# A change to a kernel

A Trainium2 kernel in Tile. Each change is traced through the code before it is run; then its result is given, and at the end why.

## The inputs

From the reference program:

~~~python
kernel_name = 'mk_decoder_postln_d2_seqx_r8_5637a0'
~~~

The reference program's inputs, by name, type and shape:

~~~text
x: float32 [32, 64, 128]
ctx_1024: float32 [32, 64, 128]
mask_BxS2_bf1: bool [32, 64]
L0_attn_Wq: float32 [128, 128]
L0_attn_bq: float32 [128]
L0_attn_Wk: float32 [128, 128]
L0_attn_bk: float32 [128]
L0_attn_Wv: float32 [128, 128]
L0_attn_bv: float32 [128]
L0_xattn_Wq: float32 [128, 128]
L0_xattn_bq: float32 [128]
L0_xattn_Wk: float32 [128, 128]
L0_xattn_bk: float32 [128]
L0_xattn_Wv: float32 [128, 128]
L0_xattn_bv: float32 [128]
L0_xattn_Wo: float32 [128, 128]
L0_xattn_bo: float32 [128]
L0_ffn_Wq: float32 [128, 128]
L0_ffn_bq: float32 [128]
L0_ffn_Wk: float32 [128, 128]
L0_ffn_bk: float32 [128]
L0_ffn_Wv: float32 [128, 128]
L0_ffn_bv: float32 [128]
L0_ffn_Wo: float32 [128, 128]
L0_ffn_bo: float32 [128]
L0_ffn_Wg: float32 [128, 8]
L0_ffn_bg: float32 [8]
L0_ffn_W1: float32 [8, 128, 512]
L0_ffn_b1: float32 [8, 512]
L0_ffn_W2: float32 [8, 512, 128]
L0_ffn_b2: float32 [8, 128]
L1_attn_w_qkv: float32 [128, 384]
L1_attn_b_qkv: float32 [384]
L1_attn_w_out: float32 [128, 128]
L1_attn_b_out: float32 [128]
L1_xattn_Wq: float32 [128, 128]
L1_xattn_bq: float32 [128]
L1_xattn_Wk: float32 [128, 128]
L1_xattn_bk: float32 [128]
L1_xattn_Wv: float32 [128, 128]
L1_xattn_bv: float32 [128]
L1_xattn_Wo: float32 [128, 128]
L1_xattn_bo: float32 [128]
L1_xattn_g0: float32 [128]
L1_xattn_b0: float32 [128]
L1_xattn_g1: float32 [128]
L1_xattn_b1: float32 [128]
L1_ffn_router_w: float32 [8, 128]
L1_ffn_w_gate: float32 [8, 256, 128]
L1_ffn_w_up: float32 [8, 256, 128]
L1_ffn_w_down: float32 [8, 128, 256]
~~~

## The kernel

This version passes the check below. Parts that the changes do not touch are left out, as marked.

~~~python
from contextlib import ExitStack
from heapq import heappush, heappop
import numpy as np
import concourse.bass as bass
import concourse.tile as tile
from concourse import mybir
from concourse.masks import make_identity
F32 = mybir.dt.float32
F16 = mybir.dt.float16
I32 = mybir.dt.int32
U8 = mybir.dt.uint8
AF = mybir.ActivationFunctionType
OP = mybir.AluOpType
AX = mybir.AxisListType
PSUM = bass.MemoryType.PSUM
DRAM = bass.MemoryType.DRAM
P = 128
NU = 8
T = 256
NT = 2
NB = 4
S = 64
WS = 16.0
E = 8
# ... lines 25 to 30 left out
CST = [len(COLS), S, 5, 1, 2 * 8, 32]
CST = [(sum(CST[:i]), sum(CST[:i + 1])) for i in range(len(CST))]
# ... lines 33 to 44 left out
    def __init__(s, kind, phys=None, place=None):
        s.kind, s.phys, s.place, s.left, s.end, s.w, s.r = kind, phys, place, 0, 0.0, [], []
class View:
# ... lines 48 to 58 left out
    rearrange, unsqueeze, to_broadcast, bitcast, partition_broadcast = map(
# ... lines 60 to 65 left out
    def region(s):
        b, pitch = mybir.dt.size(s.proto.dtype), s.buf.kind.pitch
        r0, lo = divmod(s.proto.offset * b, pitch)
        r1, hi = r0 + 1, lo + b
        for st, n in s.proto.ap:
# ... lines 71 to 80 left out
    def __init__(s, name, tiles, space, reserve=0):
        s.name, s.tiles, s.space, s.reserve = name, tiles, space, reserve
        s.free = list(range(len(tiles)))
        s.first = {}
        s.low = len(tiles)
        s.pitch = prod(tiles[0].shape[1:]) * mybir.dt.size(tiles[0].dtype)
class Node:
    __slots__ = ("calls", "engines", "pred", "succ", "bufs", "tag", "level", "wait", "ready", "start", "end", "seq", "floor")
class Engine:
# ... lines 90 to 95 left out
    def call(s, m, *a, **k):
        return s.name, m, a, k
class Plan:
# ... lines 99 to 101 left out
        s.nodes, s.kinds, s.tag, s.after, s.floor = [], {}, None, (), -1e9
    def kind(s, name, tiles, space="SB", reserve=0):
        s.kinds[name] = Kind(name, tiles, space, reserve)
    def new(s, kind, shape=None, dt=None):
        k = s.kinds[kind]
        v = View(Buf(k), k.tiles[0])
        if shape is None:
            return v
        if dt is not None and dt != v.dtype:
            v = v.bitcast(dt)
        v = v[:shape[0], :prod(shape[1:])]
        if len(shape) > 2:
            names = "abcdef"[:len(shape) - 1]
            v = v.rearrange("p (%s) -> p %s" % (" ".join(names), " ".join(names)), **dict(zip(names, shape[1:])))
        return v
    def fixed(s, tile_, space="SB"):
        b = Buf(Kind("fixed", [tile_], space), tile_)
        return View(b, tile_)
# ... lines 120 to 126 left out
    def record(s, calls, out=None, ins=None):
        e, m, a, k = calls[0]
        if out is None:
            o = k["out"] if "out" in k else a[0]
            out = [o]
            ins = [v for v in list(a) + list(k.values()) if isinstance(v, View) and v is not o]
        last = s.nodes[-1] if s.nodes else None
        merge = (e == "PE" and last is not None and last.engines[0][0] == "PE" and last.tag == s.tag
                 and last.calls[0][-1][2][0].buf is out[0].buf and last.engines[0][1] < 900)
        d = [(c[0],) + cost(*c) for c in calls]
        if merge:
            n = last
            n.calls[0].append(calls[0])
            n.engines = [("PE", n.engines[0][1] + d[0][1], n.engines[0][2] + d[0][1])]
        else:
            n = Node()
            n.calls, n.engines, n.pred, n.succ, n.bufs, n.tag = [[c] for c in calls], d, {}, [], {}, s.tag
            n.seq, n.floor = len(s.nodes), s.floor
            s.nodes.append(n)
        n.pred.update(dict.fromkeys(s.after))
        for vs, w in ((ins, False), (out, True)):
            for v in vs:
                if isinstance(v, View):
                    s.access(n, v.buf, v.region(), w)
        return n
# ... lines 152 to 165 left out
    def take(s, *views):
        n = s.nodes[-1]
        for v in views:
            if v.buf not in n.bufs:
                n.bufs[v.buf] = None
                v.buf.left += 1
    def plan(s, weight, cross=120.0, price={}, ahead=1.0):
# ... lines 173 to 198 left out
        heap = {e: [] for e in s.hw}
        events, pend, done = [0.0], [], []
        for n in s.nodes:
            if not n.wait:
# ... lines 203 to 209 stand in the diff
                stuck = [n for e in heap for _, _, n in heap[e] if n.seq not in placed]
                raise RuntimeError("no buffers left: free %s, wanted %s" % (
# ... lines 212 to 217 stand in the diff
                _, _, n = heappop(pend)
                for x in n.engines:
                    heappush(heap[x[0]], (-n.level, n.seq, n))
            while release and release[0][0] <= now + 1e-6:
                _, kn, i = heappop(release)
                s.kinds[kn].free.append(i)
            for e in free:
# ... lines 225 to 228 left out
                while h and len(skipped) < 40:
# ... lines 230 to 235 left out
                    if len(n.engines) > 1:
                        t_ = min(max(now, free[y[0]]) + y[1] * price.get(y[0], 1.0)
                                 + (0.0 if y[0] == e else ahead * sum(z[2].engines[0][1] for z in heap[y[0]] if z[0] < x[0] and len(z[2].engines) == 1))
# ... lines 239 to 241 left out
                    need = {}
                    for b in n.bufs:
                        if b.phys is None:
                            need[b.kind] = need.get(b.kind, 0) + 1
# ... lines 246 to 252 stand in the diff
                for x in skipped:
                    heappush(h, x)
                if hit is None:
                    continue
                n, (_, busy, full) = hit
# ... lines 258 to 264 left out
                elif e == "ACT":
                    f = next(q for q in n.calls if q[0][0] == e)[0][2][2]
                    if f in (AF.Exp, AF.Gelu) and f != table:
                        table = f
                        busy, full = busy + 1283.0, full + 1283.0
                elif e == "PE":
                    busy, full = clock(now, busy), full - busy
# ... lines 272 to 308 left out
        return max(n.end for n in done)
    def emit(s, mark=None):
# ... lines 311 to 319 left out
def cost(e, m, a, k):
# ... lines 321 to 324 left out
    src = k.get("in0", k.get("in_", a[1] if len(a) > 1 and isinstance(a[1], View) else o))
# ... lines 326 to 340 left out
    if e == "ACT":
        t = (51.0 if psum else 94.0) + 0.833 * n + 93.0 * sum(isinstance(k.get(q), View) for q in ("scale", "bias"))
# ... lines 343 to 345 left out
    if e == "DVE":
        fast = not psum and (m in ("tensor_copy", "tensor_scalar", "memset") or
                             m == "tensor_tensor" and all(k[q].dtype == F16 for q in ("in0", "in1")))
        t = 69.0 + (0.52 if fast else 1.042) * n + 61.0 * sum(isinstance(k.get(q), View) for q in ("scalar", "scalar1", "scalar2"))
        return t, t + 20.0
    if m == "memset":
# ... lines 352 to 359 stand in the diff
    const = ctx.enter_context(tc.tile_pool(name="const", bufs=1))
    psum = ctx.enter_context(tc.tile_pool(name="psum", bufs=1, space=PSUM))
    dram = ctx.enter_context(tc.tile_pool(name="dram", bufs=1, space=DRAM))
    def tiles(name, n, shape, dt, pool=const):
        return [pool.tile(shape, dt, name=f"{name}{i}", tag=f"{name}{i}") for i in range(int(n))]
    def fix(name, shape, dt=F32):
        return pl.fixed(tiles(name, 1, shape, dt)[0])
    pl.kind("ps", tiles("ps", 8, [P, 512], F32, psum), bass.MemoryType.PSUM, int(rp))
    pl.kind("t", tiles("t", nt, [P, 32], F32), reserve=8)
    pl.kind("h", tiles("h", nh, [P, 128], F32), reserve=1)
# ... lines 370 to 387 stand in the diff
        return v.unsqueeze(2).to_broadcast([v.shape[0], v.shape[1], n])
    def brow(r):
        return r.unsqueeze(1).to_broadcast([P, NT, r.shape[1]])
    def tok():
        return pl.new("a", [P, NT, P])
    def small(n=E, dt=None):
        return pl.new("t", [P, NT, n] if n else [P, NT], dt)
    def halves():
        t = pl.new("a", [P, 2, T], F16)
        return t[:, 0], t[:, 1]
    def mm3(o, l, r, start=True, stop=True):
        te.matmul(o, lhsT=l[0], rhs=r[0], start=start, stop=False)
        te.matmul(o, lhsT=l[0], rhs=r[1], start=False, stop=False)
        te.matmul(o, lhsT=l[1], rhs=r[0], start=False, stop=stop)
# ... lines 402 to 405 left out
    def split(x, hi, lo):
        copy(hi, x)
        tt(lo, x, hi, OP.subtract)
    def split_ps(x, hi, lo):
        copy(hi, x)
        ve.tensor_tensor(out=lo, in0=x, in1=hi, op=OP.subtract)
    pl.tag = "setup"
    ident = fix("ident", [P, P])
    pl.floor = 3e5
    pl.record([("POOL", "custom", (lambda e, i: make_identity(nc, i), ident), dict(busy=400.0, full=500.0))], [ident], [])
    pl.floor = -1e9
    cst = fix("cst", [P, NCST])
    sy.dma_start(cst, a["cst"])
    cols, rope, rb_, padc, g32, b1c = (cst[:, i:j] for i, j in CST)
    g32 = g32.rearrange("p (a e) -> p a e", a=2)
    nrow = len(ROWS) * P + E
# ... lines 422 to 431 stand in the diff
    ve.tensor_scalar(out=cols16, in0=cols, scalar1=WS, scalar2=None, op0=OP.mult)
    col = {n: cols16[:, i:i + 1] for i, n in enumerate(COLS)}
    whi = fix("whi", [P, len(SMALL), P], F16)
    wlo = fix("wlo", [P, len(SMALL), P], F16)
    W = {n: (whi[:, i, :], wlo[:, i, :]) for i, n in enumerate(SMALL)}
    W["f0_vo"] = (whi[:, 8, :], wlo[:, 8, :])
    def share(k, n):
        count = {"i": 0}
        def f():
            i = count["i"]
# ... lines 442 to 448 stand in the diff
            split(src, hi, lo)
            return
        pl.record([se.call("activation", hi, src, AF.Identity, scale=WS),
                   ve.call("tensor_scalar", out=hi, in0=src, scalar1=WS, scalar2=None, op0=OP.mult)])
        ve.scalar_tensor_tensor(out=lo, in0=src, scalar=WS, in1=hi, op0=OP.mult, op1=OP.subtract)
    def stage(lo_, hi_):
        st = pl.new("b", [P, hi_ - lo_, P])
        sy.dma_start(st, a["small"][:, lo_:hi_, :])
        return st
    rot16 = fix("rot16", [P, 2])
    ve.scalar_tensor_tensor(out=rot16, in0=rb_[:, 2:4], scalar=rb_[:, 4:5], in1=rb_[:, 0:2], op0=OP.mult, op1=OP.add)
    ve.tensor_scalar(out=rot16, in0=rot16, scalar1=WS, scalar2=None, op0=OP.mult)
    w3 = stage(0, 3)
    for i in (0, 1):
        w2 = w3[:, i, :].rearrange("p (c two) -> p c two", two=2)
        tmp = pl.new("h", [P, P])
        t2 = tmp.rearrange("p (c two) -> p c two", two=2)
        ve.tensor_tensor(out=t2[:, :, 0:1], in0=w2[:, :, 0:1], in1=w2[:, :, 1:2], op=OP.subtract)
        ve.tensor_tensor(out=t2[:, :, 1:2], in0=w2[:, :, 1:2], in1=w2[:, :, 0:1], op=OP.add)
# ... lines 468 to 473 left out
    ps = pl.new("ps")
# ... lines 475 to 478 left out
    ps = pl.new("ps")
    te.matmul(ps[:, :P], lhsT=bvb, rhs=wvo[:, 1, :], start=True, stop=True)
    ve.tensor_tensor(out=bvo, in0=ps[:, :P], in1=row["f0_bo"], op=OP.add)
# ... lines 482 to 487 left out
    sy.dma_start(bd32[64:128], a["wo_bd"])
    for b2 in (0, 1):
        h = slice(64 * b2, 64 * b2 + 64)
        for l in (0, 1):
            split_w(bdhi[h, l, :, b2, :], bdlo[h, l, :, b2, :], bd32[h, l, :, :])
    ghi = fix("ghi", [P, 2, E], F16)
    glo = fix("glo", [P, 2, E], F16)
    split_w(ghi, glo, g32)
    b2bd = fix("b2bd", [NT * E, NT, P])
    ge.memset(b2bd, 0.0)
# ... lines 498 to 529 stand in the diff
            sy.dma_start(pl.physical(k, i)[:, 24:].rearrange("j r g t -> j r (g t)"), a["pad"])
    for i in range(len(pl.kinds["s"].tiles)):
        pl.floor = 2.2e5 - 2e4 * i
        ge.memset(pl.physical("s", i), 0.0)
    for i in range(len(pl.kinds["q"].tiles)):
        pl.floor = 2e5 - 2e4 * i
        Q = pl.physical("q", i)
        ge.memset(Q, 0.0)
        ve.tensor_copy(Q[96:].rearrange("p g b j q -> p (g b j q)"), padc[96:].to_broadcast([32, 16 * T]))
    for i in range(len(pl.kinds["kv"].tiles)):
        pl.floor = 2e5 - 2e4 * i
# ... lines 541 to 547 stand in the diff
    rcode = fix("rcode", [P, NT, E])
    for e in range(E):
        ve.memset(rcode[:, :, e:e + 1], float(E - e))
# ... lines 551 to 553 left out
    zero1 = fix("zero1", [P, P])
    ve.memset(zero1, 0.0)
    ones = fix("ones", [P, P], F16)
    ve.memset(ones, 1.0)
    def kslot(b):
        return ((b & 1) << 1) | (b >> 1)
    def transpose_split(x, pairs=False, o=None):
        ps = pl.new("ps")
        for t in range(NT):
            o_ = ps[:, t * P:(t + 1) * P]
            if pairs:
                o_ = ps[:, :T].rearrange("p (u b q) -> p b u q", u=2, b=2)[:, t]
            te.transpose(o_, x[:, t, :], ident)
        hi, lo = o or halves()
# ... lines 568 to 570 left out
        ps = pl.new("ps")
        mm3(ps[:, :T], W[w], xt)
        return ps[:, :T]
    def proj_tm(xt, w):
        ps = pl.new("ps")
        for t in range(NT):
            ts = slice(t * P, (t + 1) * P)
            mm3(ps[:, ts], [v[:, ts] for v in xt], W[w])
        return ps
    def layernorm(y, res):
        st = small(6)
# ... lines 582 to 585 left out
        vv = small(0)
        ve.tensor_scalar(out=vv, in0=mv[:, :, 1], scalar1=1e-5, scalar2=None, op0=OP.add)
        rs = small(0)
        ge.tensor_tensor(out=rs, in0=vv, in1=negh, op=OP.pow)
# ... lines 590 to 602 left out
    def single_head(x, qk, xt, wv, bias, scale, y):
        psv = proj_tm(xt, wv)
        v32 = tok()
        ve.scalar_tensor_tensor(out=v32, in0=r4(psv), scalar=1.0 / WS, in1=brow(bias), op0=OP.mult, op1=OP.add)
        ps = pl.new("ps")
# ... lines 608 to 614 left out
        ve.tensor_reduce(out=mx, in_=s4, axis=AX.X, op=OP.max)
        d = pl.new("h", [P, NT, S])
        ve.tensor_tensor(out=d, in0=s4, in1=bc(mx, S), op=OP.subtract)
# ... lines 618 to 622 left out
        ve.tensor_reduce(out=ssum, in_=pb_, axis=AX.X, op=OP.add)
# ... lines 624 to 636 left out
    def bias_add(o, ps, b):
        pl.record([se.call("activation", o, ps, AF.Identity, bias=b),
                   ve.call("tensor_scalar", out=o, in0=ps, scalar1=b, scalar2=None, op0=OP.add)])
    def fm_qk(xt, bias, w, mask=None):
        ps = proj_fm(w, xt)
        x32 = pl.new("a", [P, T])
        if mask is None:
            bias_add(x32, ps, col[bias])
        else:
            ve.scalar_tensor_tensor(out=x32, in0=ps, scalar=col[bias], in1=mask, op0=OP.add, op1=OP.mult)
        hi, lo = halves()
# ... lines 648 to 660 stand in the diff
            sy.dma_start(dk.rearrange("j r g t -> j (r g) t")[:, 32 * p:32 * p + 32], v)
        if fill:
            sy.dma_start(dk[3, 30:31], fill.unsqueeze(1).to_broadcast([1, 4, T]))
        sy.dma_start(KS.rearrange("p g t -> p (g t)"), dk.rearrange("j r g t -> (j r) (g t)"))
    def mha(q, KS, V, qpairs):
# ... lines 666 to 674 stand in the diff
            bk = kslot(b) if not qpairs else b
            bs = slice(bk * S, (bk + 1) * S)
            for hp in range(8):
                g, jj = divmod(hp, 2)
                te.matmul(ps[:, hp * S:(hp + 1) * S],
                          lhsT=Q[:127, g, b, 2 * jj:2 * jj + 2, :].rearrange("p j q -> p (j q)"),
# ... lines 681 to 683 left out
        ps = pl.new("ps")
# ... lines 685 to 690 left out
        for pi in range(2):
            pso, banks = None, (pl.new("ps"), pl.new("ps"))
            for gg in range(2):
                ps = banks[gg]
                pso = pso or ps
                for g2 in range(2):
                    g = 2 * gg + g2
                    for b2 in (0, 1):
                        bk = 2 * pi + b2
                        b = bk if qpairs else pi + 2 * b2
# ... lines 701 to 721 stand in the diff
            for j in (0, 1):
                h = slice(64 * j, 64 * j + 64)
                ve.reciprocal(rc[h], o5[h, :, :, j, 8])
                ve.tensor_tensor(out=ot[h].rearrange("p b h d -> p h b d"), in0=o5[h, :, :, j, 0:8],
                                 in1=rc[h].unsqueeze(3).to_broadcast([64, 8, 2, 8]), op=OP.mult)
            ps = pl.new("ps")
            te.transpose(ps[:, :P], ot.rearrange("p b h d -> p (b h d)"), ident)
            pis = slice(pi * P, (pi + 1) * P)
            split_ps(ps[:, :P], oh[:, 0, pis], oh[:, 1, pis])
        return oh[:, 0], oh[:, 1]
    def mha_out(o, wh, wl):
        ps = pl.new("ps")
        seq = []
        for j in range(2):
            seq.append((o[0], wh, j))
            if wl is not None:
                seq.append((o[0], wl, j))
            seq.append((o[1], wh, j))
        for n, (l, w, j) in enumerate(seq):
            for u in range(2):
                te.matmul(ps[64 * u:64 * u + 64, :T], lhsT=l[:, u * P + j * S:u * P + j * S + S],
                          rhs=w[:, j, :, :].rearrange("p b n -> p (b n)"),
                          start=n == 0, stop=n == len(seq) - 1)
        return ps
    def ffn0(xt, acc, gt):
# ... lines 747 to 790 stand in the diff
            y = tok()
            for t in range(NT):
                se.activation(y[:, t, :], psy[:, t * P:(t + 1) * P], AF.Identity, scale=w[:, t])
            tt(acc, y, src, OP.add)
            return
        for t in range(NT):
            ve.scalar_tensor_tensor(out=acc[:, t, :], in0=psy[:, t * P:(t + 1) * P], scalar=w[:, t], in1=src[:, t, :],
                                    op0=OP.mult, op1=OP.add)
# ... lines 799 to 824 stand in the diff
            wt = pl.new("w")
            sy.dma_start(wt.rearrange("p a d -> p (a d)"), wdr[e * P:(e + 1) * P])
            psy = expert1(xt, (wt, wt))
            weigh(acc, psy, dw[:, :, e:e + 1], acc if e else x)
    def gates(xt, acc):
        ps = pl.new("ps")
        for t in range(NT):
            mm3(ps[:, t * E:(t + 1) * E], [v[:, t * P:(t + 1) * P] for v in xt], (ghi[:, 0, :], glo[:, 0, :]))
        lg = small()
        ve.scalar_tensor_tensor(out=lg, in0=ps[:, :NT * E].rearrange("p (t e) -> p t e", t=NT),
                                scalar=1.0 / WS, in1=brow(bg_row), op0=OP.mult, op1=OP.add)
        gm = small(0)
        ve.tensor_reduce(out=gm, in_=lg, axis=AX.X, op=OP.max)
        gx = small()
        ve.tensor_tensor(out=gx, in0=lg, in1=bc(gm, E), op=OP.subtract)
        se.activation(gx, gx, AF.Exp)
        gs = small(0)
        ve.tensor_reduce(out=gs, in_=gx, axis=AX.X, op=OP.add)
# ... lines 843 to 845 left out
        ve.scalar_tensor_tensor(out=gt, in0=gx, scalar=1.0 / (WS * WS), in1=bc(gr, E), op0=OP.mult, op1=OP.mult)
        ps = pl.new("ps")
# ... lines 848 to 850 left out
        ps = pl.new("ps")
        te.matmul(ps[:, :T], lhsT=gT, rhs=b2bd.rearrange("p t n -> p (t n)"), start=True, stop=True)
        ve.tensor_tensor(out=acc, in0=r4(ps), in1=acc, op=OP.add)
        return gt
    def router(xt):
        ps = pl.new("ps")
# ... lines 857 to 859 left out
        ve.tensor_scalar(out=lg, in0=ps[:, :NT * E].rearrange("p (t e) -> p t e", t=NT), scalar1=1.0 / WS,
                         scalar2=None, op0=OP.mult)
        ab = small()
        ve.scalar_tensor_tensor(out=ab, in0=lg, scalar=-1.0, in1=lg, op0=OP.mult, op1=OP.max)
        oh2 = pl.new("t", [P, 2, NT, E])
        mul2 = pl.new("t", [P, 2, NT])
        src = lg
        for r in (0, 1):
# ... lines 868 to 885 left out
            ve.tensor_tensor(out=rk, in0=src, in1=bc(m, E), op=OP.is_equal)
# ... lines 887 to 889 left out
            ve.tensor_tensor(out=oh2[:, r], in0=rk, in1=bc(rm, E), op=OP.is_equal)
            if not r:
                src = small()
                ve.scalar_tensor_tensor(out=src, in0=oh2[:, 0], scalar=-3.0e38, in1=lg, op0=OP.mult, op1=OP.add)
        return oh2, mul2
# ... lines 895 to 901 stand in the diff
    def store(c, x):
        sy.dma_start(out[c * T:(c + 1) * T].rearrange("(t p) d -> p t d", p=P), x)
    class Group:
        def __init__(s, i, us):
            s.us, n = list(us), len(us)
# ... lines 907 to 916 left out
            s.yi = fix(f"gY{i}", [P, n, 2, NT], I32)
            s.x = [None] * n
        def clear(s):
            m = s.rows // (4 * P)
            for q in range(4):
                sy.dma_start(s.xs[q * m * P:(q + 1) * m * P].rearrange("(p a) d -> p a d", p=P),
                             zero1.unsqueeze(1).to_broadcast([P, m, P]))
            sy.dma_start(s.xs[s.rows:], zero1)
        def enter(s, c, x, oh, mul):
# ... lines 926 to 932 stand in the diff
                g = NT * u + t
                for k in range(g + 1):
                    te.matmul(ps[:, t * E:(t + 1) * E], lhsT=tri if k == g else ones, rhs=s.A[:, k],
                              start=k == 0, stop=k == g)
            ct = pl.new("t", [P, 2, NT, E])
            for k in (0, 1):
                ve.tensor_tensor(out=ct[:, k], in0=ps[:, :NT * E].rearrange("p (t e) -> p t e", t=NT),
                                 in1=oh[:, k], op=OP.mult)
            ve.tensor_reduce(out=s.C[:, u], in_=ct, axis=AX.X, op=OP.add)
# ... lines 942 to 952 left out
        def run(s):
# ... lines 954 to 989 left out
            def load(e, o, src, i, top):
                r = e.value_load(i, min_val=0, max_val=top)
                e.dma_start(o, src[bass.ds(r, P), :])
            for j in range(nt_ // 2):
                wts = []
                xin = tok()
                for t in range(NT):
                    i = 2 * j + t
                    wt = pl.new("w")
                    for o, src, q, top, full in ((wt.rearrange("p a d -> p (a d)"), wdr, 0, (E - 1) * P, 1092.0),
                                                 (xin[:, t, :], s.xs, 1, s.rows, 182.0)):
                        ix = li[0:1, q, i:i + 1]
                        pl.record([("SP", "custom", (load, o, src, ix, top), dict(busy=1080.0, full=full))], [o], [src, ix])
                    wts.append(wt)
                xt = transpose_split(xin)
                psy = expert1(xt, wts)
                yo = tok()
                copy(yo, r4(psy))
                sy.dma_start(s.yb[2 * j * P:(2 * j + 2) * P].rearrange("(t p) d -> p t d", p=P), yo)
            for u, c in enumerate(s.us):
                acc = s.x[u]
                for k in (0, 1):
                    y = tok()
                    for t in range(NT):
                        ix = s.yi[:, u, k, t:t + 1]
                        pl.record([("POOL", "custom", (lambda e, o, yb, i: e.indirect_dma_start(
                            o, None, yb, bass.IndirectOffsetOnAxis(ap=i, axis=0)), y[:, t, :], s.yb, ix),
                            dict(busy=1060.0, full=3000.0))], [y[:, t, :]], [s.yb, ix])
                        ve.scalar_tensor_tensor(out=acc[:, t, :], in0=y[:, t, :], scalar=s.w[:, u, k, t:t + 1],
                                                in1=acc[:, t, :], op0=OP.mult, op1=OP.add)
                store(c, layernorm(acc, tok()))
# ... lines 1021 to 1031 stand in the diff
        ct = transpose_split(cx, pairs=True, o=(ct[:, 0], ct[:, 1]))
        xt = transpose_split(x)
        qk = pl.new("b", [P, 2, T])
        for i, n in enumerate(("a0_q", "a0_k")):
            ps = proj_fm(n, xt)
            ve.scalar_tensor_tensor(out=qk[:, i].rearrange("p (b s) -> p b s", b=NB),
                                    in0=ps.rearrange("p (b s) -> p b s", b=NB), scalar=rot16[:, i:i + 1],
                                    in1=rope.unsqueeze(1).to_broadcast([P, NB, S]), op0=OP.add, op1=OP.mult)
        y = tok()
        single_head(x, qk, xt, "a0_v", row["a0_bv"], 0.125, y)
        x = layernorm(y, tok())
# ... lines 1043 to 1049 stand in the diff
        keys(KS, fm_qk(ct, "x0_bk", "x0_k", mf), mrow)
        values(V, ct, "x0_v", 1.0 / WS, row["x0_bv"])
        xt = transpose_split(x)
        q = fm_qk(xt, "x0_bq", "x0_q")
        xb = add_row(x, row["x0_bo"])
        o = mha(q, KS, V, False)
        pl.after, pl.tag = (pl.nodes[-1],), "setup"
        for f in later.get(c, ()):
            f()
        pl.after, pl.tag = (), c
        ps = mha_out(o, bdhi[:, 0], bdlo[:, 0])
        y = tok()
        ve.scalar_tensor_tensor(out=y, in0=r4(ps), scalar=1.0 / WS, in1=xb, op0=OP.mult, op1=OP.add)
# ... lines 1063 to 1065 left out
        xt = transpose_split(x)
# ... lines 1067 to 1073 left out
        xt = transpose_split(x2)
# ... lines 1075 to 1079 left out
        xt = transpose_split(x, pairs=True)
        KS, V = kv_views(pl.new("kv"))
# ... lines 1082 to 1086 left out
        gate = pl.nodes[-1]
        ps = mha_out(o, bdhi[:, 1], bdlo[:, 1])
        y = tok()
        ve.scalar_tensor_tensor(out=y, in0=r4(ps), scalar=1.0 / WS, in1=xb, op0=OP.mult, op1=OP.add)
# ... lines 1091 to 1093 left out
        pl.after = (gate,)
        KS, V = kv_views(pl.new("kv"))
# ... lines 1096 to 1098 left out
        pl.after = ()
        xt = transpose_split(x)
        q = fm_qk(xt, "x1_bq", "x1_q")
        ps = proj_tm(xt, "x1_qn")
        xb = tok()
        ve.scalar_tensor_tensor(out=xb, in0=r4(ps), scalar=1.0 / WS, in1=brow(row["x1_bq"]), op0=OP.mult, op1=OP.add)
        ps = mha_out(mha(q, KS, V, False), sel, None)
        y = tok()
        ve.tensor_tensor(out=y, in0=r4(ps), in1=xb, op=OP.add)
        o1 = ln_affine(y, "x1_g0", "x1_b0")
        xt = transpose_split(o1)
        ps = proj_tm(xt, "x1_o")
        z = tok()
        ve.scalar_tensor_tensor(out=z, in0=r4(ps), scalar=1.0 / WS, in1=brow(row["x1_bo"]), op0=OP.mult, op1=OP.add)
# ... lines 1113 to 1119 left out
        xt = transpose_split(x)
        oh2, mul2 = router(xt)
# ... lines 1122 to 1126 left out
        pl.after = (pl.nodes[-1],)
        ffn1(xt, x, acc, dw)
        pl.after = ()
        store(c, layernorm(acc, tok()))
    group = [Group(i, us) for i, us in enumerate(groups)] if upto > 4 else []
    later = {0: [lambda e=e: prepare(e) for e in range(E)]}
    for g in group:
        later.setdefault(g.us[0], []).append(g.clear)
    for c in range(NU):
        pl.tag = c
        unit(c)
# ... lines 1138 to 1146 stand in the diff
    pl.emit(mark)
def rope_table():
    pos = np.arange(S, dtype=np.float32)
    inv = np.float32(10000.0) ** (np.arange(0, 64, 2, dtype=np.float32) / np.float32(64))
    rad = pos[:, None] / inv
    sc = np.stack((np.sin(rad), np.cos(rad)), axis=-1).reshape(S, -1)
    return np.repeat(sc, 2, axis=-1).astype(np.float32)
def layout(i):
    A = lambda n: np.asarray(i[n])
# ... lines 1156 to 1173 left out
    b1 = A("L0_ffn_b1").reshape(32, 128).T
    qb, kb = colv["a0_bq"], colv["a0_bk"]
    swap = np.arange(128) ^ 1
    def bd(w):
        return w.reshape(8, 2, 8, 128).transpose(0, 2, 1, 3).reshape(64, 2, 128)
    sel = np.zeros((2, 8, 8, 2, 2, 128), np.float16)
    for b2 in range(2):
        for hp in range(8):
            for d in range(8):
                for j in range(2):
                    sel[b2, hp, d, j, b2, (2 * hp + j) * 8 + d] = 1.0
    padc = np.zeros((128, 1), np.float32)
# ... lines 1186 to 1193 stand in the diff
    gate = A("L1_ffn_w_gate").transpose(2, 0, 1).reshape(128, 8, 2, 128)
    up = A("L1_ffn_w_up").transpose(2, 0, 1).reshape(128, 8, 2, 128)
    r = {
        "x": A("x").reshape(2048, 128), "ctx": A("ctx_1024").reshape(2048, 128),
        "mask": A("mask_BxS2_bf1").reshape(8, 2, 2, 64).transpose(0, 2, 1, 3).reshape(2048).view(np.uint8),
        "small": np.stack([small[n] for n in SMALL], 1),
        "cst": np.concatenate([np.stack([colv[n] for n in COLS], 1), rope_table().T / np.float32(WS), rotb, padc,
# ... lines 1201 to 1212 stand in the diff
def kernel(**inputs):
    import concourse.bacc as bacc
    from concourse.bass_utils import run_bass_kernel_spmd
    arr = layout(inputs)
    nc = bacc.Bacc("TRN2", target_bir_lowering=False, num_devices=1)
    aps = {k: nc.dram_tensor(f"in_{k}_dram", v.shape, mybir.dt.from_np(v.dtype), kind="ExternalInput").ap()
           for k, v in arr.items()}
    out = nc.dram_tensor("out_0_dram", (2048, 128), F32, kind="ExternalOutput").ap()
    with tile.TileContext(nc) as tc, tc.manual_schedule(), ExitStack() as ctx:
# ... lines 1222 to 1224 left out
~~~

## The check

Each version is built for the chip and then run in the instruction-level simulator with its race detector on. The run must end, and the outputs must be finite and agree with the reference within bounds. A version can fail by a data race, a semaphore race, a deadlock, NaN or inf, wrong values, a read of memory that it has not written, or a refusal by the build. The simulator fills memory that was never written with NaN and refuses most reads of bytes that still belong to an earlier tile. Tile gives a tile its slot at its first write; tiles of one tag take their slots in the order in which the code first writes them, while other ready work may be reordered; a deadlock over slots is found when the kernel is built. The race detector takes semaphore waits and drains, with what follows from them, as order. Queue order serves between TensorE's matmuls and transposes, except in the row-tile case below; on another engine it does not order a compute instruction's write after an earlier compute instruction's read, whatever the distance. It also counts as data races, when nothing orders them, two engines on one PSUM bank and 32-partition quadrant, reads included; two matmuls from different row tiles of one tiling mode into one bank and quadrant; and two Pool instructions in which different Q7 cores both read or both write the same 16 partitions, the cores being counted from each operand's start partition. A wait on an engine's compute instruction covers its earlier compute instructions. Most reads of SBUF or PSUM bytes last written under another tensor's name are refused, padding included.

## Change 1, to the kernel above

~~~diff
--- before.py
+++ after.py
@@ -203,7 +203,7 @@
                 heappush(pend, (0.0, n.seq, n))
         release = []
         oldest = min(left, key=lambda t: (t == "setup", order[t]))
-        todo = len(s.nodes)
+        todo, rounds = len(s.nodes), 0
         placed = set()
         while todo:
             if not events:
@@ -212,6 +212,9 @@
                     {k: len(v.free) for k, v in s.kinds.items()},
                     sorted({(str(n.tag), n.calls[0][0][:2], " ".join(b.kind.name for b in n.bufs if b.phys is None)) for n in stuck})))
             now = heappop(events)
+            rounds += 1
+            if rounds > 10 * len(s.nodes):
+                raise RuntimeError("no end")
             while events and events[0] <= now + 1e-6:
                 heappop(events)
             while pend and pend[0][0] <= now + 1e-6:
@@ -246,7 +249,7 @@
                     top = n.tag == oldest or n.tag == "setup"
                     if (all(len(k.free) >= c + (0 if top else k.reserve) for k, c in need.items())
                             and (top or s.kinds["ps"] not in need or len(s.kinds["a"].free) > s.kinds["a"].reserve
-                                 or any(b.kind.name in "ef" for b in n.bufs))):
+                                 or any(b.kind.name in "bf" for b in n.bufs))):
                         hit = (n, mine)
                         skipped.pop()
                         break
@@ -352,8 +355,8 @@
         return 60.0 + 0.83 * n, 60.0 + 0.83 * n
     t = 600.0 if k.get("op") == OP.pow else 120.0 + 3.33 * n if m == "tensor_copy" else 150.0 + (2.1 if k["in1"].dtype == F32 else 1.88) * n
     return t, t + 60.0
-def build(ctx, tc, a, out, groups=((0, 1, 2, 3), (4, 5, 6)), step=45.0, fpen=0.0, gpen=0.0, pb=8, cross=120.0, pv=1.5, pg=1.0, pa=1.0, ahead=1.0, sw=0, fb=0, ca=0,
-          nt=64, ndq=4, ndk=5, ndm=3, nh=8, na=36, nb=6, nf=4, ne=4, nq=3, nk=4, nw=5, ns=3, nc_=5, rp=1, ra=4, rb=1, upto=99, mark=None, dump_plan=None):
+def build(ctx, tc, a, out, groups=((0, 1, 2), (3, 4, 5)), offs=(0, 10, 20, 30, 40, 50, 60, 70), gpen=(0, 0, 0), cross=120.0, pv=3.0, pg=1.0, pa=1.0, ahead=1.0, sw=4, fd=8, ca=1,
+          nt=20, ndq=4, ndk=5, ndm=3, nh=6, na=26, nb=6, nf=2, nq=3, nk=4, nw=12, ns=3, nc_=6, rp=1, ra=4, rb=1, upto=99, mark=None, dump_plan=None):
     nc = tc.nc
     pl = Plan(nc)
     te, ve, se, ge, sy = pl.pe, pl.dve, pl.act, pl.pool, pl.sp
@@ -370,18 +373,17 @@
     pl.kind("a", tiles("a", na, [P, 256], F32), reserve=int(ra))
     pl.kind("b", tiles("b", nb, [P, 512], F32), reserve=int(rb))
     pl.kind("f", tiles("f", nf, [P, 2, 512], F16))
-    pl.kind("e", tiles("e", ne, [P, 2, 512], F16))
-    pl.kind("c", tiles("c", nc_, [P, 320], F32))
+    pl.kind("c", tiles("c", nc_, [P, 2, T], F16))
     pl.kind("q", tiles("q", nq, [P, 4, NB, 4, S], F16))
-    pl.kind("kv", tiles("kv", nk, [P, 4 * T + 4 * NT * 16 * 9], F16))
+    pl.kind("kv", tiles("kv", nk, [P, 2 * T + 2 * NT * 16 * 9], F32))
     pl.kind("s", tiles("s", ns, [P, NT, P], F32))
     pl.kind("w", tiles("w", nw, [P, 12, P], F16))
     pl.kind("dq", tiles("dq", ndq, [4, 24, 4, T], F16, dram), bass.MemoryType.DRAM)
     pl.kind("dk", tiles("dk", ndk, [4, 32, 4, T], F16, dram), bass.MemoryType.DRAM)
     pl.kind("dm", tiles("dm", ndm, [4, 32, 4, T], F16, dram), bass.MemoryType.DRAM)
     def kv_views(v):
-        return (v[:, :4 * T].rearrange("p (g t) -> p g t", g=4),
-                v[:, 4 * T:].rearrange("p (x b h d) -> p x b h d", x=2, b=2, d=9))
+        return (v[:, :2 * T].bitcast(F16).rearrange("p (g t) -> p g t", g=4),
+                v[:, 2 * T:].rearrange("p (b h d) -> p b h d", b=2, d=9))
     def r4(v):
         return v[:, :T].rearrange("p (t d) -> p t d", t=NT)
     def bc(v, n):
@@ -422,10 +424,12 @@
     rows = fix("rows", [P, nrow + 104])
     sy.dma_start(rows, a["rows"].partition_broadcast(P))
     ict = rows[:, nrow:]
-    cst16 = fix("cst16", [P, 4 * P + P + E], F16)
+    mask = fix("mask", [P, NU * T], U8)
+    sy.dma_start(mask, a["mask"].partition_broadcast(P))
+    cst16 = fix("cst16", [P, 4 * P + P], F16)
     sy.dma_start(cst16, a["cst16"])
     sel = cst16[:, :4 * P].rearrange("p (a b n) -> p a b n", a=2, b=2)
-    tri, b1s = cst16[:, 4 * P:5 * P], cst16[:40, 5 * P:]
+    tri = cst16[:, 4 * P:]
     row = {n: rows[:, i * P:(i + 1) * P] for i, n in enumerate(ROWS)}
     bg_row = rows[:, len(ROWS) * P:nrow]
     cols16 = fix("cols16", [P, len(COLS)])
@@ -442,7 +446,7 @@
             count["i"] = i + 1
             return (i + 1) * k // n > i * k // n
         return f
-    pick_w, pick_f, pick_c = share(sw, 16), share(fb, 16), share(ca, 16)
+    pick_w, pick_c = share(sw, 16), share(ca, 16)
     def split_w(hi, lo, src):
         if src.buf.kind.space == "SB" and pick_w():
             se.activation(src, src, AF.Identity, scale=WS)
@@ -498,32 +502,33 @@
     for t in range(NT):
         sy.dma_start(b2bd[E * t:E * t + E, t, :], a["b2"])
     ve.tensor_scalar(out=b2bd, in0=b2bd, scalar1=WS * WS, scalar2=None, op0=OP.mult)
-    b1r = fix("b1r", [40, 4, P], F16)
-    ge.memset(b1r, 0.0)
-    b32 = pl.new("b", [40, 4, P])
-    for h in (0, 32):
-        sy.dma_start(b32[h:h + E], a["b1"])
-        ve.tensor_scalar(out=b1r[h:h + E], in0=b32[h:h + E], scalar1=WS, scalar2=None, op0=OP.mult)
-    ve.scalar_tensor_tensor(out=b1r[32:32 + E], in0=b32[32:32 + E], scalar=WS, in1=b1r[32:32 + E],
-                            op0=OP.mult, op1=OP.subtract)
     ve.tensor_scalar(out=b1c, in0=b1c, scalar1=WS, scalar2=None, op0=OP.mult)
     w1hi = fix("w1hi", [P, E, 4, P], F16)
     w1lo = fix("w1lo", [P, E, 4, P], F16)
-    w2hi = fix("w2hi", [P, E, 4, P], F16)
-    w2lo = fix("w2lo", [P, E, 4, P], F16)
+    w2 = fix("w2", [P, E, 4, P])
+    in32 = [(e + 1) * fd // E > e * fd // E for e in range(E)]
+    def w2_halves(e):
+        v = w2[:, e].rearrange("p f n -> p (f n)").bitcast(F16).rearrange("p (x f n) -> p x f n", x=2, f=4)
+        return v[:, 0], v[:, 1]
     for e in range(E):
-        for key, hi, lo in (("w1", w1hi, w1lo), ("w2", w2hi, w2lo)):
+        for key in ("w1", "w2"):
             st = pl.new("b", [P, 4, P])
             sy.dma_start(st, a[key][:, e])
-            split_w(hi[:, e], lo[:, e], st)
+            if key == "w1":
+                split_w(w1hi[:, e], w1lo[:, e], st)
+            elif in32[e]:
+                pl.record([se.call("activation", w2[:, e], st, AF.Identity, scale=WS),
+                           ve.call("tensor_scalar", out=w2[:, e], in0=st, scalar1=WS, scalar2=None, op0=OP.mult)])
+            else:
+                split_w(*w2_halves(e), st)
     wdr = pl.fixed(dram.tile([E * P, 12 * P], F16, name="wdr"), bass.MemoryType.DRAM)
     def prepare(e):
-        wt = pl.new("w")
-        for key, n, o in (("gu", 4, 0), ("dn", 2, 8)):
-            st = pl.new("b", [P, n, P])
-            sy.dma_start(st, a[key][:, e])
-            split_w(wt[:, o:o + n, :], wt[:, o + n:o + 2 * n, :], st)
-        sy.dma_start(wdr[e * P:(e + 1) * P], wt.rearrange("p a d -> p (a d)"))
+        wt, st = pl.new("w"), pl.new("w").rearrange("p a d -> p (a d)").bitcast(F32).rearrange("p (a d) -> p a d", a=6)
+        sy.dma_start(st, a["gd"][:, e])
+        split_w(wt[:, 0:4, :], wt[:, 4:8, :], st[:, 0:4])
+        w = wdr[e * P:(e + 1) * P]
+        sy.dma_start(w[:, :8 * P], wt[:, 0:8, :].rearrange("p a d -> p (a d)"))
+        sy.dma_start(w[:, 8 * P:].bitcast(F32), st[:, 4:6, :].rearrange("p a d -> p (a d)"))
     for k in ("dm", "dk"):
         for i in range(len(pl.kinds[k].tiles)):
             pl.floor = 2e5 - 2e4 * i
@@ -541,7 +546,7 @@
         V = kv_views(pl.physical("kv", i))[1]
         ge.memset(V, 0.0)
         for b2 in (0, 1):
-            ve.memset(V[64 * b2:64 * b2 + 64, 0, b2, :, 8:9], 1.0)
+            ve.memset(V[64 * b2:64 * b2 + 64, b2, :, 8:9], 1.0)
     pl.floor = -1e9
     negh = fix("negh", [P, NT])
     ve.memset(negh, -0.5)
@@ -648,13 +653,12 @@
         split(x32, hi, lo)
         return hi, lo
     def values(V, xt, w, scale, bias):
-        ps = proj_tm(xt, w)
-        v32 = tok()
-        ve.scalar_tensor_tensor(out=v32, in0=r4(ps), scalar=scale, in1=brow(bias), op0=OP.mult, op1=OP.add)
-        vv = v32.rearrange("p t (h d) -> p (t h) d", d=8)
+        ps = r4(proj_tm(xt, w)).rearrange("p t (h d) -> p t h d", d=8)
         for b2 in (0, 1):
             h = slice(64 * b2, 64 * b2 + 64)
-            split(vv[h], V[h, 0, b2, :, 0:8], V[h, 1, b2, :, 0:8])
+            ve.scalar_tensor_tensor(out=V[h, b2, :, 0:8].rearrange("p (t h) d -> p t h d", t=NT), in0=ps[h], scalar=scale,
+                                    in1=bias[h].rearrange("p (h d) -> p h d", d=8).unsqueeze(1).to_broadcast([64, NT, 16, 8]),
+                                    op0=OP.mult, op1=OP.add)
     def keys(KS, k, fill=None):
         dk = pl.new("dm" if fill else "dk")
         for p, v in ((0, k[0]), (2, k[0]), (1, k[1])):
@@ -666,9 +670,9 @@
         dq, Q = pl.new("dq"), pl.new("q")
         for p, v in ((0, q[0]), (1, q[0]), (2, q[1])):
             sy.dma_start(dq.rearrange("j r g t -> j (r g) t")[:, 32 * p:32 * p + 32], v)
-        Q4 = Q.rearrange("p g b j q -> p (g b) j q")
         for j in range(4):
-            sy.dma_start(Q4[32 * j:32 * j + 24, :, j, :], dq[j].rearrange("r g (b q) -> r (g b) q", q=S))
+            sy.dma_start(Q[32 * j:32 * j + 24].rearrange("p g b j q -> p (g b) j q")[:, :, j, :],
+                         dq[j].rearrange("r g (b q) -> r (g b) q", q=S))
         mx = pl.new("t", [P, 4, NB, 2])
         for b in range(NB):
             ps = pl.new("ps")
@@ -701,21 +705,15 @@
                         te.matmul(ps[64 * b2:64 * b2 + 64, g2 * 256:(g2 + 1) * 256],
                                   lhsT=KS[:, g, bk * S:(bk + 1) * S],
                                   rhs=Q[:, g, b, :, :].rearrange("p j q -> p (j q)"), start=True, stop=True)
-                p32, ph = pl.new("b"), pl.new("e")
-                pl.take(p32, ph, *banks)
-                ph, pl_ = ph[:, 0], ph[:, 1]
+                p32 = pl.new("b")
+                pl.take(p32, *banks)
                 se.activation(p32, ps, AF.Exp, scale=1.0 / (WS * WS * 8.0 ** 0.5))
-                split(p32, ph, pl_)
                 for h4 in range(4):
                     hp = 4 * gg + h4
                     o_ = pso[:, hp * 36:(hp + 1) * 36]
                     js = slice(h4 * P, (h4 + 1) * P)
                     hs = slice(pi * 16 + 2 * hp, pi * 16 + 2 * hp + 2)
-                    vh = V[:, 0, :, hs, :].rearrange("p b h d -> p b (h d)")
-                    vl = V[:, 1, :, hs, :].rearrange("p b h d -> p b (h d)")
-                    te.matmul(o_, lhsT=ph[:, js], rhs=vh, start=True, stop=False)
-                    te.matmul(o_, lhsT=ph[:, js], rhs=vl, start=False, stop=False)
-                    te.matmul(o_, lhsT=pl_[:, js], rhs=vh, start=False, stop=True)
+                    te.matmul(o_, lhsT=p32[:, js], rhs=V[:, :, hs, :].rearrange("p b h d -> p b (h d)"), start=True, stop=True)
             o5 = pso[:, :288].rearrange("p (hp b j d) -> p hp b j d", hp=8, b=2, j=2)
             ot = pl.new("h", [P, 2, 8, 8])
             rc = pl.new("t", [P, 8, 2])
@@ -747,44 +745,32 @@
         for e in range(E):
             psy, banks = None, (pl.new("ps"), pl.new("ps"))
             for fp in range(2):
-                ps = banks[fp]
-                hh = pl.new("f")
-                hh, hl = hh[:, 0], hh[:, 1]
-                on_pe = e < pb
-                alt = on_pe and pick_f()
-                h32 = None if on_pe and not alt else pl.new("b")
+                ps, h32 = banks[fp], pl.new("b")
+                h16 = None if in32[e] else pl.new("f")
                 for f2 in range(2):
                     f = 2 * fp + f2
+                    mm3(ps[:, f2 * T:(f2 + 1) * T], (w1hi[:, e, f, :], w1lo[:, e, f, :]), xt)
+                pl.take(h32, *banks, *([] if in32[e] else [h16]))
+                for f2 in range(2):
                     fs = slice(f2 * T, (f2 + 1) * T)
-                    if on_pe:
-                        te.matmul(ps[:, fs], lhsT=b1r[:, f, :], rhs=b1s[:, e:e + 1].to_broadcast([40, T]),
-                                  start=True, stop=False)
-                    mm3(ps[:, fs], (w1hi[:, e, f, :], w1lo[:, e, f, :]), xt, start=not on_pe)
-                pl.take(hh, *banks, *([h32] if h32 else []))
-                if alt:
-                    pl.record([se.call("activation", h32, ps, AF.Relu),
-                               ve.call("tensor_scalar", out=h32, in0=ps, scalar1=0.0, scalar2=None, op0=OP.max)])
-                    split(h32, hh, hl)
-                elif on_pe:
-                    pl.record([se.call("activation", hh, ps, AF.Relu),
-                               ve.call("tensor_scalar", out=hh, in0=ps, scalar1=0.0, scalar2=None, op0=OP.max)])
-                    ve.scalar_tensor_tensor(out=hl, in0=ps, scalar=0.0, in1=hh, op0=OP.max, op1=OP.subtract)
-                else:
-                    for f2 in range(2):
-                        fs = slice(f2 * T, (f2 + 1) * T)
-                        bcol = b1c[:, 4 * e + 2 * fp + f2:4 * e + 2 * fp + f2 + 1]
-                        pl.record([se.call("activation", h32[:, fs], ps[:, fs], AF.Relu, bias=bcol),
-                                   ve.call("tensor_scalar", out=h32[:, fs], in0=ps[:, fs], scalar1=bcol, scalar2=0.0,
-                                           op0=OP.add, op1=OP.max)])
+                    bcol = b1c[:, 4 * e + 2 * fp + f2:4 * e + 2 * fp + f2 + 1]
+                    pl.record([se.call("activation", h32[:, fs], ps[:, fs], AF.Relu, bias=bcol),
+                               ve.call("tensor_scalar", out=h32[:, fs], in0=ps[:, fs], scalar1=bcol, scalar2=0.0,
+                                       op0=OP.add, op1=OP.max)])
+                if not in32[e]:
+                    hh, hl = h16[:, 0], h16[:, 1]
                     split(h32, hh, hl)
                 psy = psy or ps
                 for f2 in range(2):
                     f = 2 * fp + f2
                     for t in range(NT):
                         ts = slice(f2 * T + t * P, f2 * T + (t + 1) * P)
-                        mm3(psy[:, t * P:(t + 1) * P], (hh[:, ts], hl[:, ts]),
-                            (w2hi[:, e, f, :], w2lo[:, e, f, :]),
-                            start=f == 0 and t == 0, stop=f == 3 and t == NT - 1)
+                        o_, first, last = psy[:, t * P:(t + 1) * P], f == 0 and t == 0, f == 3 and t == NT - 1
+                        if in32[e]:
+                            te.matmul(o_, lhsT=h32[:, ts], rhs=w2[:, e, f, :], start=first, stop=last)
+                        else:
+                            hi, lo = w2_halves(e)
+                            mm3(o_, (hh[:, ts], hl[:, ts]), (hi[:, f, :], lo[:, f, :]), start=first, stop=last)
             weigh(acc, psy, gt[:, :, e:e + 1], acc)
     def weigh(acc, psy, w, src):
         if pick_c():
@@ -799,26 +785,23 @@
     def expert1(xt, wts):
         pg, pu = pl.new("ps"), pl.new("ps")
         th = pl.new("b")
-        hh = pl.new("f")
-        hh, hl = hh[:, 0], hh[:, 1]
         parts = ((slice(0, T), wts[0]),) if wts[0] is wts[1] else ((slice(0, P), wts[0]), (slice(P, T), wts[1]))
         for pp, o in ((pg, 0), (pu, 2)):
             for f in range(2):
                 for ts, wt in parts:
                     mm3(pp[:, f * T + ts.start:f * T + ts.stop], (wt[:, o + f, :], wt[:, 4 + o + f, :]),
                         [v[:, ts] for v in xt])
-                    pl.take(pg, pu, th, hh)
+                    pl.take(pg, pu, th)
         se.activation(th, pg, AF.Tanh, scale=0.5 / WS)
         ve.scalar_tensor_tensor(out=th, in0=th, scalar=1.0, in1=pg, op0=OP.add, op1=OP.mult)
         ve.scalar_tensor_tensor(out=th, in0=th, scalar=0.5 / WS, in1=pu, op0=OP.mult, op1=OP.mult)
-        split(th, hh, hl)
         psy = pg
         for f in range(2):
             for t in range(NT):
                 ts = slice(f * T + t * P, f * T + (t + 1) * P)
-                wt = wts[t]
-                mm3(psy[:, t * P:(t + 1) * P], (hh[:, ts], hl[:, ts]), (wt[:, 8 + f, :], wt[:, 10 + f, :]),
-                    start=f == 0 and t == 0, stop=f == 1 and t == NT - 1)
+                te.matmul(psy[:, t * P:(t + 1) * P], lhsT=th[:, ts],
+                          rhs=wts[t][:, 8 + 2 * f:10 + 2 * f, :].rearrange("p a d -> p (a d)").bitcast(F32),
+                          start=f == 0 and t == 0, stop=f == 1 and t == NT - 1)
         return psy
     def ffn1(xt, x, acc, dw):
         for e in range(E):
@@ -895,7 +878,7 @@
     def expert_weights(oh2, mul2):
         dw, w = small(), small()
         for k, o in ((0, dw), (1, w)):
-            ve.scalar_tensor_tensor(out=o, in0=oh2[:, k], scalar=1.0 / (WS * WS), in1=bc(mul2[:, k], E),
+            ve.scalar_tensor_tensor(out=o, in0=oh2[:, k], scalar=1.0 / WS, in1=bc(mul2[:, k], E),
                                     op0=OP.mult, op1=OP.mult)
         ve.tensor_tensor(out=dw, in0=dw, in1=w, op=OP.add)
         return dw
@@ -926,7 +909,7 @@
             u = s.us.index(c)
             s.x[u] = x
             ve.tensor_copy(s.oh[:, u], oh)
-            ve.tensor_scalar(out=s.w[:, u], in0=mul, scalar1=1.0 / (WS * WS), scalar2=None, op0=OP.mult)
+            ve.tensor_scalar(out=s.w[:, u], in0=mul, scalar1=1.0 / WS, scalar2=None, op0=OP.mult)
             ve.tensor_tensor(out=s.A[:, 2 * u:2 * u + 2], in0=oh[:, 0], in1=oh[:, 1], op=OP.add)
             ps = pl.new("ps")
             for t in range(NT):
@@ -1021,11 +1004,10 @@
     def unit(c):
         tok_ = slice(c * T, (c + 1) * T)
         ct = pl.new("c")
-        m8 = ct[:, T:].bitcast(U8)
-        ct = ct[:, :T].bitcast(F16).rearrange("p (x t) -> p x t", x=2)
-        pl.after = (sy.dma_start(m8, a["mask"][tok_].partition_broadcast(P)),)
         x = tok()
-        sy.dma_start(x, a["x"][tok_].rearrange("(t p) d -> p t d", p=P))
+        n = sy.dma_start(x, a["x"][tok_].rearrange("(t p) d -> p t d", p=P))
+        pl.take(ct)
+        pl.after = (n,)
         cx = tok()
         sy.dma_start(cx, a["ctx"][tok_].rearrange("(t p) d -> p t d", p=P))
         pl.after = ()
@@ -1043,7 +1025,7 @@
         if upto == 0:
             return store(c, x)
         mf = pl.new("h", [P, T], F16)
-        ve.tensor_copy(mf, m8)
+        ve.tensor_copy(mf, mask[:, tok_])
         mrow = pl.new("h", [1, T], F16)
         ve.tensor_scalar(out=mrow, in0=mf[0:1, :], scalar1=-1.0, scalar2=MKV, op0=OP.add, op1=OP.mult)
         KS, V = kv_views(pl.new("kv"))
@@ -1138,9 +1120,9 @@
     for g in group:
         pl.tag = g.tag
         g.run()
-    weight = {c: -1000.0 * step * c for c in range(NU)}
-    for i, g in enumerate(group):
-        weight[g.tag] = weight[g.us[-1]] - gpen * 1000.0
+    weight = {c: -1000.0 * o for c, o in enumerate(offs)}
+    for g, o in zip(group, gpen):
+        weight[g.tag] = weight[g.us[-1]] - 1000.0 * o
     t = pl.plan(weight, cross, {"DVE": pv, "POOL": pg, "ACT": pa}, ahead)
     if dump_plan is not None:
         dump_plan(pl, t)
@@ -1186,8 +1168,6 @@
     padc[126] = MQV
     pad = np.zeros((4, 8, 1024), np.float16)
     pad[3, 7] = SHIFT
-    b1s = np.zeros((128, 8), np.float16)
-    b1s[0:8] = b1s[32:40] = np.eye(8)
     rotb = np.stack([qb, kb, qb[swap], kb[swap], np.where(np.arange(128) % 2 == 0, -1.0, 1.0).astype(np.float32)], 1)
     ints = np.concatenate([np.arange(8), 128 * np.arange(8), np.tril(np.ones((8, 8)), -1).reshape(64),
                            np.arange(24)]).astype(np.float32)
@@ -1201,12 +1181,11 @@
                                A("L0_ffn_Wg"), A("L1_ffn_router_w").T, b1], 1),
         "rows": np.concatenate([rowv[n] for n in ROWS] + [A("L0_ffn_bg"), ints]),
         "wo_bd": np.stack([bd(A("L0_xattn_Wo").T), bd(A("L1_attn_w_out"))], 1),
-        "cst16": np.concatenate([sel.reshape(128, 512), np.triu(np.ones((128, 128), np.float16), 1), b1s], 1),
-        "b2": A("L0_ffn_b2"), "b1": A("L0_ffn_b1").reshape(8, 4, 128),
+        "cst16": np.concatenate([sel.reshape(128, 512), np.triu(np.ones((128, 128), np.float16), 1)], 1),
+        "b2": A("L0_ffn_b2"),
         "w1": A("L0_ffn_W1").transpose(1, 0, 2).reshape(128, 8, 4, 128),
         "w2": A("L0_ffn_W2").reshape(8, 4, 128, 128).transpose(2, 0, 1, 3),
-        "gu": np.concatenate([gate, up], 2),
-        "dn": A("L1_ffn_w_down").transpose(0, 2, 1).reshape(8, 2, 128, 128).transpose(2, 0, 1, 3),
+        "gd": np.concatenate([gate, up, A("L1_ffn_w_down").transpose(0, 2, 1).reshape(8, 2, 128, 128).transpose(2, 0, 1, 3)], 2),
         "pad": pad,
     }
     return {k: np.ascontiguousarray(v) for k, v in r.items()}
~~~

### Trace

1. The diff, hunk by hunk.
- Planner: a `rounds` guard; the exemption string `"ef"` becomes `"bf"`.
- `build` defaults: three-unit groups, `fd=8`, `sw=4`, `ca=1`, `nt=20`, `nh=6`, `na=26`, `nf=2`, `nw=12`, `nc_=6`.
- Kinds: `e` removed; `c` is F16 `[P, 2, T]`; `kv` is F32; `V` has the axes `p b h d`.
- New fixed `mask` U8 `[P, NU*T]`; `b1s` and `b1r` removed.
- `w2` is one F32 tile; `prepare` stages `gd` through a second `w` tile and stores the down weights as raw F32 in `wdr`.
- `values` writes `V` straight from PSUM; the `Q` DMA is sliced differently; the PV product is one fp32 matmul.
- `ffn0`: bias in the Relu step, fp32 second matmul. `expert1`: fp32 down matmul.
- Two scales go from `1/(WS*WS)` to `1/WS`.
- `unit`: `ct` taken on the `x` load; `mf` reads `mask`. New weights; `layout` gains `gd`.

2. Planner guard. The limit is ten rounds per node. The lines that push events (in 258 to 264 and 272 to 308) are left out, so the round count cannot be formed. `offs` has 8 entries for `NU = 8`, and `zip(group, gpen)` gives 2 pairs. Units 6 and 7 belong to no group and take the dense `ffn1` path, as unit 7 did.

3. SBUF per partition, change in bytes.
- `t`: −44×128 = −5632; `h`: −2×512 = −1024; `a`: −10×1024 = −10240.
- `f`: −2×2048 = −4096; `e`: −4×2048 = −8192; `c`: 6×1024 − 5×1280 = −256.
- `kv`: old (1024+1152)×2 = 4352, new (512+576)×4 = 4352: 0.
- `w`: +7×3072 = +21504; `mask`: +2048; `b1r`: −1024; `cst16`: −16.
- `w2`: 16384 against 8192+8192: 0.
- The sum is −30480 + 23552 = −6928, and the groups hold 6 units instead of 7. SBUF use falls.

4. Buffer counts. Grouped units keep `s.x[u] = x` in kind `a` until `run`: at most 6 of 26 tiles. `t` has 20 tiles with reserve 8. `prepare` needs two `w` tiles of 12. Whether the planner ends in "no buffers left" depends on omitted allocation lines and on the whole schedule; the `top` branch ignores reserves for the oldest tag. This stays a residual risk of a build refusal.

5. `V` layout. `v[:, 2*T:]` has 576 floats; with `b=2, d=9` the head axis is 32 = NT×16. Setup does `ge.memset(V, 0.0)` and then writes the ones at `V[64*b2:.., b2, :, 8:9]`. `values` writes `V[h, b2, :, 0:8]` as `[64, 2, 16, 8]`; `ps[h]` and the broadcast bias have the same shape. It has one PSUM input. `in1=bias[h]` is the only SBUF tensor input, so no pair of SBUF inputs starts in different quadrants. Blocks with `b != b2` keep their zeros, since nothing writes there. The memset loop covers every physical `kv` tile per its header. The access patterns are written as four-dimensional, with three free dims.

6. PV matmul. `lhsT=p32[:, js]` is F32 `[128, 128]`; `rhs` is F32 `[128, 2, 18]`, 36 columns into `pso[:, hp*36:(hp+1)*36]`. Both operands are fp32, like `lhsT=gT, rhs=b2bd` in `gates`. `hs` runs from 0:2 to 30:32, inside 32. Each matmul has `start=True, stop=True`, so clearing the bank's bits harms no open sum; the Trainium skill, "PSUM — Partial Sum Buffer", states that such a clear leaves the data. `pso` is `banks[0]`, read by the Exp of `gg=0` before `p32` exists, and each matmul depends on its `p32`. For `gg=1` the Exp reads `banks[1]`, a different bank from the one written.

7. `Q` DMA. Old: `Q4[32j:32j+24, :, j, :]`. New: slice partitions first, rearrange, take `[:, :, j, :]`. Shape `[24, 16, 64]` in both, same bytes.

8. `ffn0`. `in32[e]` is `(e+1)*8//8 > e*8//8`, true for e = 0, 3 and 7 alike; `w2_halves` and kind `f` go unused. `w2[:, e]` holds 16×W2. `ps` holds 16×(W1·x) and `b1c` is scaled by WS once, so `h32` is 16×h and `psy` is 256×y; `gt` keeps `1/(WS*WS)`. The bias column index runs 0 to 31, inside the 32 columns of `b1c`.
Accumulation: `psy = banks[0]`. f=0,t=0 has `start`, clearing the bank's bits; f=0,t=1 finds columns 128:256 clear and overwrites; f=1 to 3 add. The `mm3` calls of `fp=1`, with `start=True`, go to `banks[1]` and leave these bits alone.

9. Could the Relu of `f2=0` read bank `ps` while TensorE writes columns 256:512 of it? Both `mm3` calls are recorded before either Relu. The two Relu steps may also be placed on different engines, ScalarE and VectorE, on disjoint columns of one bank, which would collide if unordered. Tile serializes same-bank pairs of two engines within one tile, and each `ps` is one tile filling a bank. How `tc.manual_schedule()` and the omitted `access` lines treat this is not printed. The `psy` writes need both halves? f=0 reads only `h32[:, 0:256]`, so its write to bank 0 could meet the second Relu's read; the same tracking of the tile `ps` orders that pair.

10. `prepare` and `expert1`. `st` is 1536 F16 = 768 F32 = `[6, 128]`, matching `gd` (2 gate, 2 up, 2 down). `split_w` may scale `src` in place, but only `st[:, 0:4]`; `st[:, 4:6]` stays unscaled. `w[:, 8*P:]` is 512 F16 = 256 F32, matching 2×128; source and destination are both F32, so no cast on the SP queue. The two DMAs fill all 1536 columns of `wdr`. The later `wt` load is a full F16 copy. `wts[t][:, 8:10]` and `[:, 10:12]` bitcast to 128 F32 each, starting at byte 2048 and 2560, aligned. `th` = (1+tanh(g/2))·16g·(0.5/16)·16u = 16·silu(g)·u; with unscaled down weights `psy` is 16×y, and both `1/WS` edits match. Raw F32 bits travel as F16 through the `wt` DMAs, and some low halves read as F16 NaN patterns; no engine computes on them as F16. Whether the simulator inspects DMA payloads for NaN is not stated by the Trainium skill.

11. `mask` and `ct`. `mask` is written whole by one DMA; `mask[:, tok_]` ends at 2048 for c = 7. `ct[:, 0]`, `ct[:, 1]` are written by `transpose_split` before `keys` reads them; `pl.take(ct)` only reserves a tile.

12. Weighing. No printed line gives a certain fault: shapes, scales, start flags and first writes close. The possible faults are a planner refusal from the smaller pools or the round guard, a NaN report on F32 bits moved as F16, and a bank conflict in step 9. The riskiest new access is the F32 view of `wts[t][:, 8+2f:10+2f]`, closed by `sy.dma_start(w[:, 8 * P:].bitcast(F32), st[:, 4:6, :]...)`. The forecast is a pass.

Verdict before the run: it passes the check (chance of passing: 66 in 100).

### Result

The version produced NaN or inf.

~~~text
NonfiniteError: wdr_191 has 1037 nan elements, 0.5274454752604167%
~~~

## Trying a fix

Step 10 found this fault: 1037 of 196608 elements, 0.527%, is one expert's [128, 1536] F16 block of `wdr`. Its 32768 raw low halves make about 1024 NaN patterns. `wdr` and every transfer of it must be viewed as F32, where pairs of finite F16 stay finite.

~~~diff
--- before.py
+++ after.py
@@ -522,5 +522,5 @@
             else:
                 split_w(*w2_halves(e), st)
-    wdr = pl.fixed(dram.tile([E * P, 12 * P], F16, name="wdr"), bass.MemoryType.DRAM)
+    wdr = pl.fixed(dram.tile([E * P, 6 * P], F32, name="wdr"), bass.MemoryType.DRAM)
     def prepare(e):
         wt, st = pl.new("w"), pl.new("w").rearrange("p a d -> p (a d)").bitcast(F32).rearrange("p (a d) -> p a d", a=6)
@@ -528,6 +528,6 @@
         split_w(wt[:, 0:4, :], wt[:, 4:8, :], st[:, 0:4])
         w = wdr[e * P:(e + 1) * P]
-        sy.dma_start(w[:, :8 * P], wt[:, 0:8, :].rearrange("p a d -> p (a d)"))
-        sy.dma_start(w[:, 8 * P:].bitcast(F32), st[:, 4:6, :].rearrange("p a d -> p (a d)"))
+        sy.dma_start(w[:, :4 * P], wt[:, 0:8, :].rearrange("p a d -> p (a d)").bitcast(F32))
+        sy.dma_start(w[:, 4 * P:], st[:, 4:6, :].rearrange("p a d -> p (a d)"))
     for k in ("dm", "dk"):
         for i in range(len(pl.kinds[k].tiles)):
@@ -807,5 +807,5 @@
         for e in range(E):
             wt = pl.new("w")
-            sy.dma_start(wt.rearrange("p a d -> p (a d)"), wdr[e * P:(e + 1) * P])
+            sy.dma_start(wt.rearrange("p a d -> p (a d)").bitcast(F32), wdr[e * P:(e + 1) * P])
             psy = expert1(xt, (wt, wt))
             weigh(acc, psy, dw[:, :, e:e + 1], acc if e else x)
@@ -980,5 +980,5 @@
                     i = 2 * j + t
                     wt = pl.new("w")
-                    for o, src, q, top, full in ((wt.rearrange("p a d -> p (a d)"), wdr, 0, (E - 1) * P, 1092.0),
+                    for o, src, q, top, full in ((wt.rearrange("p a d -> p (a d)").bitcast(F32), wdr, 0, (E - 1) * P, 1092.0),
                                                  (xin[:, t, :], s.xs, 1, s.rows, 182.0)):
                         ix = li[0:1, q, i:i + 1]
~~~

Both loads and both stores now move F32 on each side, with the same bytes, row pitch and row indices. An F32 exponent of all ones would need an infinite or NaN upper F16, which the gate and up halves lack. No space or tile count changes. The remaining risk is a later fault in the fp32 down product or the grouped run that the NaN stop hid, so a pass is likely. Chance of passing: 84 in 100.

The patched version passed the check.

The run confirms that moving these bytes as F32 ends the report; the version was not run on a chip. It only quiets the check: the bytes and row pitch are the same, and no part of the change is given up. "every transfer of it must be viewed as F32" is too strong: the store of `wt[:, 0:8, :]` carries finite F16 halves. "Step 10 found this fault" also says too much: step 10 named the NaN patterns but left open whether the check would report them. No run tested the hunks singly, and no further printed place shows the slip.

## Why change 1 failed

The check judges an operand by the dtype it is accessed as. The runs bear this out: kind `w` stays F16 and its tiles hold raw F32 words, yet their F32 views pass. Before the change `wdr` held only F16 results of `split_w`.

By the code, the F16 loads do not cast and the matmul reads those bytes as F32, so the values should arrive intact (inferred, not run on a chip).

The trace in hindsight. Step 10 reached the cause and then stopped at "Whether the simulator inspects DMA payloads for NaN is not stated", which left it open. The check lists NaN or inf as a failure apart from its demand on the outputs, and the printed shapes gave the count. With real weights the patterns were to be expected on any schedule.

Step 12 is false where it says "No printed line gives a certain fault" and forecasts a pass. It ranked this as merely possible and called the riskiest access "closed by" the `bitcast(F32)` DMA, the very line that plants the patterns. That line closes only the question of the first write.

Step 1 also listed `fd=8` but omitted `pv` going from 1.5 to 3.0. The byte sum of step 3, −6928, recounts correctly. The planner refusal did not occur. The patched version leaves the Relu pair of step 9 unchanged, and it passed in the simulator.

To carry over. When a change stores F32 words and then moves them through an F16 view, count the low halves that read as NaN: about 1 in 32 for real weights. Treat them as NaN that the check will report even if no engine computes on them.
